# A change to a kernel

A Trainium2 kernel in raw Bass. Each change is traced through the code before it is run; then its result is given, and at the end why.

## The inputs

From the reference program:

~~~python
kernel_name = 'mk_adaln_d1_jaxref_r4_8b40f5'
~~~

The reference program's inputs, by name, type and shape:

~~~text
L0_attn_x: float32 [4, 1024, 256]
L0_attn_Wq: float32 [256, 256]
L0_attn_bq: float32 [256]
L0_attn_Wk: float32 [256, 256]
L0_attn_bk: float32 [256]
L0_attn_Wv: float32 [256, 256]
L0_attn_bv: float32 [256]
L0_ffn_gate_w: float32 [256, 8]
L0_ffn_dense_1_w: float32 [8, 1024, 256]
L0_ffn_dense_1_b: float32 [8, 1024]
L0_ffn_dense_2_w: float32 [8, 256, 512]
L0_ffn_dense_2_b: float32 [8, 256]
L0_c: float32 [4, 256]
L0_wmod: float32 [256, 1536]
~~~

## The kernel

This version passes the check below. Parts that the changes do not touch are left out, as marked.

~~~python
import math
from contextlib import ExitStack
import numpy as np
import concourse.bass as bass
from concourse import mybir
ALU = mybir.AluOpType
ACT = mybir.ActivationFunctionType
F32 = mybir.dt.float32
BF16 = mybir.dt.bfloat16
FP16 = mybir.dt.float16
I32 = mybir.dt.int32
U32 = mybir.dt.uint32
AX_X = mybir.AxisListType.X
P = 128
BATCH, SEQ, D = 4, 1024, 256
TOKENS = BATCH * SEQ
KD = D // P
EXPERTS, HID = 8, 512
KF = HID // P
TOP_K = 2
BLK = 512
NBLK = TOKENS // BLK
TPB = BLK // P
# ... lines 24 to 44 left out
HI, LO = 0, 1
SPLIT = ((HI, HI), (LO, HI), (HI, LO))
# ... lines 47 to 81 left out
def adaln_moe_kernel(nc, x, wqkv, bqkv, gate_w, w1, b1, w2, b2, c_t, wmod, dft, idft, ident, tri, iota, ramp, out):
# ... lines 83 to 91 left out
    with ExitStack() as ctx:
        def sb(name, shape, dt=F32):
            return ctx.enter_context(nc.sbuf_tensor(name, shape, dt))
        def sem(name):
            return ctx.enter_context(nc.semaphore(name))
        def sems(name, n):
            return [sem(f"{name}{i}") for i in range(n)]
        w1_sb = sb("w1_sb", [P, 2, EXPERTS * KD * 2 * HID], FP16)
        w_stage = sb("w_stage", [P, 2, WCH])
        ident_sb = sb("ident_sb", [P, P])
        ident_h = sb("ident_h", [P, P], FP16)
        ident_sw = sb("ident_sw", [P, P])
        ident_neg = sb("ident_neg", [P, P], FP16)
# ... lines 105 to 117 left out
            assert cursor[0] <= REGION, cursor
            return region[:, cursor[0] - n:cursor[0]]
        XS = 4
        x_sb = carve(XS * TPB * D).rearrange("p (s j d) -> p s j d", s=XS, j=TPB)
        n_sb = carve(TPB * D).rearrange("p (j d) -> p j d", j=TPB)
        h_t = carve(KD * BLK).rearrange("p (k n) -> p k n", k=KD)
        NB = BLK + TPB
        z_flat = carve(2 * 6 * NB)
        z = z_flat.rearrange("p (s c r n) -> p s c r n", s=2, c=3, r=2)
        sq = carve(6 * BLK).rearrange("p (c r n) -> p c r n", c=3, r=2)
        m_flat = carve(2 * 3 * NB)
        mag = m_flat.rearrange("p (s c n) -> p s c n", s=2, c=3)
        extra_at = cursor[0]
        den = carve(NB)
        rec = carve(NB)
        uk = carve(2 * NB).rearrange("p (r n) -> p r n", r=2)
        p_flat = carve(4 * NB)
        prod = p_flat.rearrange("p (a r n) -> p a r n", a=2, r=2)
        s_flat = carve(4 * BLK)
        s_run = s_flat.rearrange("p (s r n) -> p s r n", s=2, r=2)
        x2 = carve(TPB * D).rearrange("p (j d) -> p j d", j=TPB)
        h2_parts = carve(TPB * D).bitcast(FP16).rearrange("p (j a d) -> p j a d", j=TPB, a=2)
        h2_rows = h2_parts.rearrange("p j a d -> p (j a d)").bitcast(I32).rearrange("p (j d) -> p j d", j=TPB)
        mod_bc = carve(BATCH * 3 * D).rearrange("p (b m d) -> p b m d", b=BATCH, m=3)
        NF = 2 * P + 1
        w_spec = carve(3 * KD * NF).rearrange("p (c k f) -> p c k f", c=3, k=KD)
        idft_sb = carve(2 * D).rearrange("p (r d) -> p r d", r=2)
        idft_ga = carve(2 * D).rearrange("p (r d) -> p r d", r=2)
        gate_h = carve(KD * EXPERTS).bitcast(FP16).rearrange("p (a k e) -> p a k e", a=2, k=KD)
        tri_sb = carve(2 * P).rearrange("p (a n) -> p a n", a=2)
        bias_f = carve(9)
        sca_t = carve(4 * BATCH).rearrange("p (w k b) -> p w k b", w=2, k=KD)
        stats = carve(2 * TPB * 6).rearrange("p (w j s) -> p w j s", w=2, j=TPB)
        mv = carve(2 * TPB * 2).rearrange("p (w j s) -> p w j s", w=2, j=TPB)
        mv1 = carve(2 * TPB * 2).rearrange("p (s j a) -> p s j a", s=2, j=TPB)
        rstd = carve(3 * TPB).rearrange("p (w j) -> p w j", w=3)
        ny_run = carve(2 * TPB + 1)
        ny_g = carve(TPB)
        shift1 = carve(2 * TPB).rearrange("p (s j) -> p s j", s=2)
        eps_col = carve(1)
# ... lines 158 to 163 stand in the diff
        bq_sb = rec[:, 0:KD * 3].rearrange("p (k c) -> p k c", k=KD)
        c_sb = rec[:, 16:16 + KD * BATCH].rearrange("p (k b) -> p k b", k=KD)
        c_sig = rec[:, 32:32 + KD * BATCH].rearrange("p (k b) -> p k b", k=KD)
        c_silu = rec[:, 48:48 + KD * BATCH].rearrange("p (k b) -> p k b", k=KD)
        gate_sb = rec[:, 64:64 + KD * EXPERTS].rearrange("p (k e) -> p k e", k=KD)
        w_extra = region[:, extra_at:extra_at + 2 * WCH].rearrange("p (s n) -> p s n", s=2)
        x_last = w_spec.rearrange("p c k f -> p (c k f)")[:, 0:TPB * D].rearrange("p (j d) -> p j d", j=TPB)
        cursor[0] = 0
        w2_sb = carve(EXPERTS * KF * D).bitcast(FP16).rearrange("p (a n) -> p a n", a=2)
        xg_raw = carve(XG * SUB * ROW)
        xg = xg_raw.bitcast(FP16).rearrange("p (s u d) -> p s u d", s=XG, u=SUB)
        xg_rows = xg_raw.bitcast(I32).rearrange("p (s u d) -> p s u d", s=XG, u=SUB)
        xg_t = carve(2 * SUB * D).bitcast(FP16).rearrange("p (s c n) -> p s c n", s=2, c=2 * KD)
        gs = carve(SUB * HID).rearrange("p (f n) -> p f n", f=KF)
        vv = carve(2 * SUB * HID).rearrange("p (s f n) -> p s f n", s=2, f=KF)
        hid = carve(2 * SUB * HID).bitcast(FP16).rearrange("p (s a f n) -> p s a f n", s=2, a=2, f=KF)
        cursor[0] = max(cursor[0], extra_at + 2 * WCH)
        b1_t = carve(EXPERTS * 2 * KF).rearrange("p (e a q) -> p e a q", e=EXPERTS, a=2)
        b2_bc = carve(EXPERTS * D)
        y_sb = w_stage[:, 1, 0:2 * SUB * D].rearrange("p (s u d) -> p s u d", s=2, u=SUB)
        gather_idx = carve(SLOT_COLS).bitcast(I32)
        scatter_idx = carve(SLOT_COLS).bitcast(I32)
        te_word = carve(SIX + 1).bitcast(I32)
        second = carve(SLOT_COLS)
        pw_now = carve(2 * SUB).rearrange("p (s u) -> p s u", s=2)
        te_cmp = carve(TE * EXPERTS).rearrange("p (i e) -> p i e", e=EXPERTS)
        perm = carve(3 * SLOT_COLS).rearrange("p (a i) -> p a i", a=3)
        tile_e = carve(TE)
        words = carve(SIX + 1)
        spare = carve(SUB)
        pw_tmp = carve(2 * TILES).rearrange("p (a t) -> p a t", a=2)
        pw_row = carve(4 * TILES).rearrange("p (t a) -> p t a", a=4)
        assert cursor[0] <= extra_at + 2 * WCH + 8 * BLK
        cursor[0] = extra_at + 2 * WCH + 8 * BLK
        hi_hot = carve(SLOT_COLS * PCOLS // 2).bitcast(FP16).rearrange("p (i c) -> p i c", c=PCOLS)
        hi_val = carve(SLOT_COLS * PCOLS // 2).bitcast(FP16).rearrange("p (i c) -> p i c", c=PCOLS)
        PARTS = 4
        PC = PCOLS // PARTS
        in_part = carve(PCOLS // 2).bitcast(FP16)
        part_at = carve(PARTS)
# ... lines 204 to 206 left out
        lo_hot = carve(P * PCOLS // 2).bitcast(FP16).rearrange("p (i c) -> p i c", c=PCOLS)
        ramp_sb = carve((P + 1) * PCOLS // 2).bitcast(FP16)
# ... lines 209 to 213 left out
        keep = carve(EXPERTS * (C1 + 2) // 2).bitcast(BF16)[:, 0:EXPERTS * (C1 + 1)].rearrange("p (e c) -> p e c", e=EXPERTS)
        ahead = carve(EXPERTS * (C1 + 2) // 2).bitcast(BF16)[:, 0:EXPERTS * (C1 + 1)].rearrange("p (e c) -> p e c", e=EXPERTS)
        picked2 = carve(EXPERTS * (C2 + 2) // 2).bitcast(BF16)[:, 0:EXPERTS * (C2 + 1)].rearrange("p (e c) -> p e c", e=EXPERTS)
        keep2 = carve(EXPERTS * (C2 + 2) // 2).bitcast(BF16)[:, 0:EXPERTS * (C2 + 1)].rearrange("p (e c) -> p e c", e=EXPERTS)
        ahead2 = carve(EXPERTS * (C2 + 2) // 2).bitcast(BF16)[:, 0:EXPERTS * (C2 + 1)].rearrange("p (e c) -> p e c", e=EXPERTS)
        sel = carve(PCOLS * EXPERTS).rearrange("p (c e) -> p c e", e=EXPERTS)
        pick = carve(PCOLS)
        rank = carve(PCOLS)
        rank_i = carve(2 * PCOLS).bitcast(I32).rearrange("p (a c) -> p a c", a=2)
        lo16 = carve(PCOLS // 2).bitcast(FP16)
        hi16 = carve(PCOLS // 2).bitcast(FP16)
        small = carve(14 * EXPERTS).rearrange("p (a e) -> p a e", e=EXPERTS)
        base_b = carve(EXPERTS // 2).bitcast(BF16)
        odd_e, room = carve(SMALL), carve(1)
        odd_at = carve(SMALL * EXPERTS).rearrange("p (i e) -> p i e", e=EXPERTS)
        lift = lo_hot.rearrange("p i c -> p (i c)")[:, 0:2 * PCOLS * EXPERTS].bitcast(F32).rearrange(
            "p (e c) -> p e c", e=EXPERTS)
        pcol1 = carve(2)
        assert cursor[0] <= extra_at, (cursor, extra_at)
        ps = ctx.enter_context(nc.psum_tensor("ps", [P, 8, 512], F32))
        TP, OUT, ROT0 = 0, 2, 4
        def rot(item):
            return ps[:, ROT0 + place[item] % ROT, :]
        c_in, sca_in, wmod_in, wraw_in, bq_in, ident_in, const_in, bias_in, mod_out, mod_in = (sem(n) for n in (
            "c_in sca_in wmod_in wraw_in bq_in ident_in const_in bias_in mod_out mod_in").split())
        x_in = sems("x_in", XS)
        x2_out, h2_out = sem("x2_out"), sem("h2_out")
        x2_sum, x1_own = sem("x2_sum"), sem("x1_own")
        (sig_done, silu_done, sca_mm, sca_copied, sca_ready, pe_setup, act_setup, mod_mm, mod_copied, mod_ready, ga_ready,
         ln1_stats, ln1_agg, ln1_std, ln1_rstd, ln1_shift, n_ready, tp_done, ht_ready, z_mm, z_ready, sq_ready,
         mag_ready, root_ready, eps_ready, den_ready, all_ready, rec_ready, rkv_ready, rq_ready, uk_ready,
         prod_ready, scan_ready, uq_ready, x1_ready, g_ready, nymm, ny_out, ny_zero, ny_kvd,
         pre_mm, ny_done, row_mm, row_ready, idft_done, x2_ready, ln2_stats,
         ln2_agg, ln2_std, ln2_rstd, h2_mid, h2_ready, tp2_done, h2t_ready, gate_mm, gate_ready) = (
            sem(n) for n in (
                "sig_done silu_done sca_mm sca_copied sca_ready pe_setup act_setup mod_mm mod_copied mod_ready ga_ready "
                "ln1_stats ln1_agg ln1_std ln1_rstd ln1_shift n_ready tp_done ht_ready z_mm z_ready sq_ready "
                "mag_ready root_ready eps_ready den_ready all_ready rec_ready rkv_ready rq_ready uk_ready "
                "prod_ready scan_ready uq_ready x1_ready g_ready nymm ny_out ny_zero ny_kvd "
# ... lines 253 to 261 stand in the diff
        w_in = sems("w_in", 4)
        iota_in, gb_in = sem("iota_in"), sem("gb_in")
        w_lo = sems("w_lo", 2)
        lo_mm, w_hi, gate_split, h2_hi, h2_lo, hid_hi, y_mid = (sem(n) for n in (
            "lo_mm w_hi gate_split h2_hi h2_lo hid_hi y_mid").split())
        gathered = sems("gathered", XG)
        xgt, scattered = sems("xgt", 2), sems("scattered", 2)
        pw_set, pw_ready, gb_out, pw_out, spare_out = (sem(n) for n in (
            "pw_set pw_ready gb_out pw_out spare_out").split())
        (up_g, up_v, gs_ready, gs_clip, v_ready, h_ready, hid_ready, down_done,
         y_ready, b1_ready) = (sem(n) for n in (
            "up_g up_v gs_ready gs_clip v_ready h_ready hid_ready down_done "
            "y_ready b1_ready").split())
        block = ctx.enter_context(nc.Block())
        def bank_free(e, item):
            n = place[item] - ROT
            if n >= 0:
                kind, t, i = order[n]
                s, v = {"z": (z_ready, 6 * t + i + 1), "ny": (ny_out, 2 * t + 2), "pre": (ny_done, t + 1),
                        "lo": (w_lo[i % 4 // 2], 2 * t + i % 2 + 1),
                        "gate": (gate_ready, t + 1), "row": (row_ready, t + 1)}[kind]
                e.wait_ge(s, v)
        W1_CHUNKS = EXPERTS * KD * 2 * HID // WCH
        W_CHUNKS = W1_CHUNKS + EXPERTS * KF * D // WCH
        W2_ORDER = (0, 1, 4, 5, 6, 7, 2, 3)
        LAST = NBLK - 1
        def stage_of(n):
            return n % 2 + 2 * (n in (18, 19, 22, 23))
        def staged(n):
            return w_extra[:, n % 2, :] if stage_of(n) >= 2 else w_stage[:, n % 2, :]
        def arrivals(n):
            return n // 2 + 1 if n < 18 else {9: 1, 10: 10, 11: 2}[n // 2]
        def load_weights(sp, n):
            if n in (18, 19):
                sp.wait_ge(prod_ready, 2 * NBLK)
            elif n >= 20:
                sp.wait_ge(w_lo[n % 2], 2 * (n // 2 - 1))
            elif n >= 2:
                sp.wait_ge(w_lo[n % 2], 2 * (n // 2))
            at = (n if n < W1_CHUNKS else W2_ORDER[n - W1_CHUNKS]) * WCH
            src = (w1 if n < W1_CHUNKS else w2)[:, at:at + WCH]
            sp.dma_start(staged(n), src).then_inc(w_in[stage_of(n)], 16)
        def parts_of(n):
            if n < W1_CHUNKS:
                return [w1_sb[:, a, n * WCH:(n + 1) * WCH] for a in (HI, LO)]
            at = W2_ORDER[n - W1_CHUNKS] * WCH
            return [w2_sb[:, a, at:at + WCH] for a in (HI, LO)]
        @block.sync
        def _(sp):
# ... lines 311 to 332 left out
                if t != 2 and b < BATCH:
                    sp.wait_ge(gb_in, 16 * (b // 2 + 1))
                    gain = gb_bc[:, b % 2, :].bitcast(I32).unsqueeze(1).to_broadcast([P, SEQ // P, D])
                    sp.dma_start(hs_gb[b], gain).then_inc(gb_out, 16)
                if t == BATCH + 1:
                    sp.dma_start(out[TOKENS:OUT_ROWS, :].rearrange("(u p) d -> p u d", p=P), gb_bc[:, 0:SUB, :]).then_inc(spare_out, 16)
                if t + XS < NBLK:
                    sp.dma_start(x_sb[:, (t + XS) % XS], x_blk[t + XS]).then_inc(x_in[t % XS], 16)
                if t < LAST - 1:
                    for n in (2 * t + 6, 2 * t + 7):
                        load_weights(sp, n)
                else:
                    for n in (18, 19):
                        load_weights(sp, n)
                    sp.wait_ge(mag_ready, NBLK)
                    sp.dma_start(ramp_sb, ramp.partition_broadcast(P)).then_inc(ramp_in, 16)
                    for n in (20, 21):
                        load_weights(sp, n)
                sp.wait_ge(h2_lo, t + 1)
                sp.dma_start(hs_blk[t], h2_rows).then_inc(h2_out, 16)
            sp.wait_ge(l_x2, 2)
            sp.dma_start(out_blk[LAST], x_last).then_inc(x2_out, 16)
            sp.wait_ge(idft_done, NBLK)
            sp.dma_start(b1_t.rearrange("p e a q -> p (e a q)"), b1).then_inc(bias_in, 16)
            sp.dma_start(b2_bc, b2.partition_broadcast(P)).then_inc(bias_in, 16)
            sp.wait_ge(l_lo, 2)
            sp.dma_start(hs_blk[LAST], h2_rows).then_inc(h2_out, 16)
            sp.wait_ge(pw_ready, 1)
            sp.dma_start(hs_pw, pw_row.rearrange("p t a -> p (t a)").bitcast(I32).rearrange("p (t a) -> p t a", a=4)
                         ).then_inc(pw_out, 16)
            for n in (22, 23):
                load_weights(sp, n)
            for t in range(2, MOE_TILES):
                sp.wait_ge(gathered[t % XG], moved(t, XG))
                sp.wait_ge(up_v, 2 * (t - 1))
                for u in range(subs(t)):
                    sp.dma_start_transpose(xg_t[:, t % 2, :, u * P:(u + 1) * P], xg[:, t % XG, u, 0:2 * D]
                                           ).then_inc(xgt[t % 2], 16)
            for t in range(MOE_TILES - 2, MOE_TILES):
# ... lines 372 to 377 stand in the diff
                    for kd in range(KD):
                        for ke in range(KD):
                            mm = pe.matmul(ps[:, c * KD + kd, 0:NF], wraw[:, c, ke, kd * P:(kd + 1) * P],
                                           dft_sb[:, ke, :], start=(ke == 0), stop=(ke == KD - 1))
                        mm.then_inc(pe_setup, 1)
                scale_columns()
            def bias_products():
                pe.wait_ge(bq_in, 32)
                for r in range(3):
                    for ke in range(KD):
                        lhs = dft_sb[:, ke, r * P:(r + 1) * P] if r < 2 else alt_rep
                        mm = pe.matmul(ps[:, 6, 3 * r:3 * r + 3], lhs, bq_sb[:, ke, :],
                                       start=(ke == 0), stop=(ke == KD - 1))
                mm.then_inc(pe_setup, 1)
            def scale_columns():
                pe.wait_ge(sca_in, 16)
                pe.wait_ge(silu_done, 1)
                for w in range(2):
                    for kd in range(KD):
                        for ke in range(KD):
                            at = w * D + kd * P
                            mm = pe.matmul(ps[:, 7, (w * KD + kd) * BATCH:(w * KD + kd + 1) * BATCH],
                                           wmod_sb[:, ke, at:at + P], c_silu[:, ke, :],
                                           start=(ke == 0), stop=(ke == KD - 1))
                mm.then_inc(sca_mm, 1)
            def modulation_rows():
                pe.wait_ge(wmod_in, 16)
                for half in range(2):
                    for ke in range(KD):
                        mm = pe.matmul(ps[0:BATCH, OUT + half, :], c_silu[:, ke, :],
                                       wmod_sb[:, ke, (2 + 2 * half) * D:(4 + 2 * half) * D],
                                       start=(ke == 0), stop=(ke == KD - 1))
                    mm.then_inc(mod_mm, 1)
            def transpose_rows(src, t, done):
                for k in range(KD):
                    for j in range(TPB):
                        mm = pe.transpose(ps[:, TP + k, j * P:(j + 1) * P], src[:, j, k * P:(k + 1) * P],
                                          ident_sb[:])
                    mm.then_inc(done, 1)
# ... lines 417 to 459 left out
            def gate_rows(t):
                pe.wait_ge(h2_lo, t + 1)
                pe.wait_ge(ht_ready, KD * min(t + 4, NBLK))
                for k in range(KD):
                    bank = ps[:, TP + k, :].bitcast(FP16)
                    for a in (HI, LO):
                        for j in range(TPB):
                            mm = pe.transpose(bank[:, a * BLK + j * P:a * BLK + (j + 1) * P],
                                              h2_parts[:, j, a, k * P:(k + 1) * P], ident_h[:])
                    mm.then_inc(tp2_done, 1)
            def gate(t):
                pe.wait_ge(h2t_ready, KD * (t + 1))
                bank_free(pe, ("gate", t, 0))
                for j in range(TPB):
                    n = 0
                    for k in range(KD):
                        cols = h_t[:, k, :].bitcast(FP16)
                        for xa, wa in SPLIT:
                            mm = pe.matmul(rot(("gate", t, 0))[:, j * EXPERTS:(j + 1) * EXPERTS],
                                           cols[:, xa * BLK + j * P:xa * BLK + (j + 1) * P], gate_h[:, wa, k, :],
# ... lines 480 to 482 left out
            def low_piece(t, i):
# ... lines 484 to 489 left out
                pe.matmul(rot(("lo", t, i)), ident_neg[:], parts_of(n)[HI][:, at:at + BLK],
                          start=False, stop=True).then_inc(lo_mm, 1)
            def low_weights(t):
                for i in range(4):
# ... lines 494 to 497 left out
                    pe.matmul(ps[:, TP + i % 2, :], ident_sw[:], staged(n)[:, at:at + BLK], start=True, stop=False)
                    pe.matmul(ps[:, TP + i % 2, :], ident_neg[:], parts_of(n)[HI][:, at:at + BLK],
# ... lines 500 to 506 left out
            def inverse(t):
# ... lines 508 to 511 left out
                for j in range(TPB):
                    cols = ps[:, OUT + j // 2, (j % 2) * D:(j % 2 + 1) * D]
                    if t == LAST:
                        pe.matmul(cols, ident_sb[:], x_sb[:, t % XS, j, :], start=True, stop=False)
# ... lines 516 to 518 left out
                    pe.matmul(cols, prod[:, 0, RE, j * P:(j + 1) * P], idft_ga[:, RE, :], start=(t < LAST), stop=False)
# ... lines 520 to 522 left out
                    mm = pe.matmul(cols, prod[:, 0, IM, j * P:(j + 1) * P], idft_ga[:, IM, :], start=False, stop=True)
# ... lines 524 to 526 left out
            def rank_totals():
                pe.wait_ge(late_ready, 1)
                pe.wait_ge(row_ready, NBLK)
                pe.matmul(rot(("row", LAST, 0))[:, 0:EXPERTS], tri_b[:, 1, :], ahead2[:, :, C2],
                          start=True, stop=True).then_inc(late_mm, 1)
            def rank_all():
                pe.wait_ge(w_lo[1], 2 * NBLK + 2)
                pe.wait_ge(base_ready, 1)
                bank = rot(("lo", NBLK, 3)).rearrange("p (e c) -> p e c", e=EXPERTS)
                for at, n, hot, before in ((0, C1, picked, ahead), (C1, C2, picked2, ahead2)):
                    cols = bank[:, :, at:at + n]
                    pe.matmul(cols, tri_b[:, 0, :], hot[:, :, 1:n + 1], start=True, stop=False)
                    pe.matmul(cols, tri_b[:, 1, :], before[:, :, 0:n], start=False, stop=False)
                    mm = pe.matmul(cols, tri_b[0:1, 1, :], base_b[0:1, :].unsqueeze(2).to_broadcast([1, EXPERTS, n]),
                                   start=False, stop=True)
                mm.then_inc(rank_mm, 1)
            def last_rows(h):
                pe.wait_ge(l_lo, h + 1)
                for k in range(KD):
                    bank = ps[:, TP + k, :].bitcast(FP16)
                    for a in (HI, LO):
                        for j in (2 * h, 2 * h + 1):
                            mm = pe.transpose(bank[:, a * BLK + j * P:a * BLK + (j + 1) * P],
                                              h2_parts[:, j, a, k * P:(k + 1) * P], ident_h[:])
                    mm.then_inc(l_tp, 1)
            def last_gate(h):
                pe.wait_ge(l_ht, KD * (h + 1))
                bank_free(pe, ("gate", LAST, 0))
                for j in (2 * h, 2 * h + 1):
                    n = 0
                    for k in range(KD):
                        cols = h_t[:, k, :].bitcast(FP16)
                        for xa, wa in SPLIT:
                            mm = pe.matmul(rot(("gate", LAST, 0))[:, j * EXPERTS:(j + 1) * EXPERTS],
                                           cols[:, xa * BLK + j * P:xa * BLK + (j + 1) * P], gate_h[:, wa, k, :],
                                           start=(n == 0), stop=(n == 3 * KD - 1))
                            n += 1
                mm.then_inc(l_gate, 1)
            def place_pairs():
                pe.wait_ge(l_x2, 2)
                for c in range(PCOLS):
                    q = c // PC
                    if c % PC == 0:
                        pe.wait_ge(lo_made, q + 1)
                        pe.wait_ge(row_made, q + 1)
# ... lines 572 to 581 stand in the diff
                    modulation_rows()
                    project(1)
                    low_piece(0, 0)
                elif t == 0:
                    transform(1)
                    nyquist_sums(0)
                    nyquist_cols(1)
                    nyquist_row(0)
                    low_piece(1, 0)
                    low_piece(1, 1)
                    inverse(0)
                    low_piece(1, 2)
                    low_piece(1, 3)
                    continue
                elif t + 1 < NBLK:
                    project(t + 1)
                    transform(t + 1)
                    low_piece(t + 1, 0)
                    nyquist_cols(t + 1)
                else:
                    low_piece(t + 1, 0)
                if t >= 2:
                    gate_rows(t - 2)
                low_piece(t + 1, 1)
                if t >= 0:
                    nyquist_sums(t)
                if t >= 2:
                    gate(t - 2)
                low_piece(t + 1, 2)
                if t >= 0:
                    nyquist_row(t)
                low_piece(t + 1, 3)
                if t >= 0:
                    inverse(t)
            gate_rows(LAST - 1)
            gate(LAST - 1)
            for h in range(2):
                last_rows(h)
                last_gate(h)
            rank_totals()
# ... lines 622 to 626 left out
            YB, GV = 2, 4
            def first_rows(t):
                pe.wait_ge(gathered[t], 16 * SUB)
                bank = ps[:, 3 - t, :].bitcast(FP16)
                for u in range(SUB):
                    for c in range(2 * KD):
                        mm = pe.transpose(bank[:, c * MT + u * P:c * MT + (u + 1) * P], xg[:, t, u, c * P:(c + 1) * P],
                                          ident_h[:])
                mm.then_inc(first_tp, 1)
            def up(t, s, e, landed, between=None, wide=MT):
                if landed is None:
                    pe.wait_ge(first_x, t + 1)
                else:
                    pe.wait_ge(xgt[s], landed)
                for half in range(2):
                    for a, freed, done in ((0, gs_ready, up_g), (1, v_ready, up_v)):
                        if not isinstance(t, int) or t >= 1:
                            pe.wait_ge(freed, 2 * t + half - 1)
                        for f in (2 * half, 2 * half + 1):
                            n = 0
                            for k in range(KD):
                                for wa in (HI, LO):
                                    w = w1_sb[:, wa, bass.ds(e * (KD * 2 * HID) + (k * 2 + a) * HID + f * P, P)]
                                    for xa in (HI, LO)[:2 - wa]:
                                        mm = pe.matmul(ps[:, GV + 2 * half + a, (f % 2) * MT:(f % 2) * MT + wide], w,
                                                       xg_t[:, s, xa * KD + k, 0:wide],
                                                       start=(n == 0), stop=(n == 3 * KD - 1))
                                        n += 1
                        mm.then_inc(done, 1)
                    if half == 0 and between is not None:
                        between()
            def down(t, s, e, parts=SUB):
                pe.wait_ge(hid_ready, t + 1)
                if not isinstance(t, int):
                    pe.wait_ge(y_ready, SUB * (t - 1))
                elif t >= 2:
                    pe.wait_ge(y_ready, col_of(t - 1))
                for u in range(parts):
                    n = 0
                    for k in range(KF):
                        for wa in (HI, LO):
                            w = w2_sb[:, wa, bass.ds(e * (KF * D) + k * D, D)]
                            for xa in (HI, LO)[:2 - wa]:
                                mm = pe.matmul(ps[:, YB + s, u * D:(u + 1) * D], hid[:, s, xa, k, u * P:(u + 1) * P], w,
                                               start=(n == 0), stop=(n == 3 * KF - 1))
                                n += 1
                mm.then_inc(down_done, 1)
            def experts(n):
                word = pe.value_load(te_word[0:1, bass.ds(n, 1)], min_val=0, max_val=8 ** (XG + 1) - 1)
                return [word >> (3 * m) & 7 for m in range(XG + 1)]
            def six_turns(n, first=False):
                e = experts(n)
                for m in range(XG):
                    t = XG * n + m
                    up(t + 1, (m + 1) % 2, e[m + 1], None if first and m == 0 else 16 * SUB * (3 * n + (m + 1) // 2))
# ... lines 682 to 688 stand in the diff
            six_turns(0, first=True)
            with pe.Fori(1, ROUNDS) as n:
                six_turns(n)
            for t in range(XG * ROUNDS, MOE_TILES):
                if t % XG == 0:
                    e = experts(t // XG)
                if t + 1 < MOE_TILES:
                    up(t + 1, (t + 1) % 2, e[t % XG + 1], moved(t + 1, 2, 2), wide=P * subs(t + 1))
                down(t, t % 2, e[t % XG], parts=subs(t))
        @block.scalar
        def _(act):
            nc.scalar.dma_start(c_sb, c_t).then_inc(c_in, 16)
            nc.scalar.dma_start(dft_sb, dft[:, :, 0:NF]).then_inc(wraw_in, 16)
            nc.scalar.dma_start(ident_sb[:], ident).then_inc(ident_in, 16)
            nc.scalar.dma_start(alt_rep, tri[:, 3, :]).then_inc(bq_in, 16)
            nc.scalar.dma_start(bq_sb, bqkv).then_inc(bq_in, 16)
            nc.scalar.dma_start(idft_sb, idft).then_inc(const_in, 16)
            nc.scalar.dma_start(gate_sb, gate_w).then_inc(const_in, 16)
            nc.scalar.dma_start(tri_sb, tri[:, 0:2, :]).then_inc(const_in, 16)
            nc.scalar.dma_start(iota_all[:], iota).then_inc(iota_in, 16)
            act.wait_ge(c_in, 16)
            nc.scalar.activation(c_sig, c_sb, ACT.Sigmoid).then_inc(sig_done, 1)
            def weight_in(n):
                act.wait_ge(pe_setup, n + 1)
                nc.scalar.activation(w_spec[:, n // KD, n % KD, :], ps[:, n, 0:NF], ACT.Copy).then_inc(act_setup, 1)
            def scales_in():
                act.wait_ge(sca_mm, 1)
                nc.scalar.activation(sca_t.rearrange("p w k b -> p (w k b)"), ps[:, 7, 0:4 * BATCH],
                                     ACT.Copy).then_inc(sca_copied, 1)
            def bias_in_columns():
                act.wait_ge(pe_setup, 7)
                nc.scalar.activation(bias_f, ps[:, 6, 0:9], ACT.Copy).then_inc(act_setup, 1)
            def modulation_rows():
                for half in range(2):
                    act.wait_ge(mod_mm, half + 1)
                    nc.scalar.activation(mod_rows[:, 2 * half:2 * half + 2, :],
                                         ps[0:BATCH, OUT + half, :].rearrange("b (m d) -> b m d", m=2),
                                         ACT.Copy).then_inc(mod_copied, 1)
            def project(t):
                act.wait_ge(ln1_agg, TPB * (t + 1))
# ... lines 729 to 738 left out
            def spectra(t):
# ... lines 740 to 742 left out
                for k in range(KD):
# ... lines 744 to 748 left out
                    nc.scalar.activation(h_t[:, k, :], ps[:, TP + k, :], ACT.Identity,
                                         bias=sca_t[:, 0, k, b:b + 1],
                                         scale=sca_t[:, 1, k, b:b + 1]).then_inc(ht_ready, 1)
            def evacuate(t):
# ... lines 753 to 759 left out
                for c in range(3):
# ... lines 761 to 769 left out
                    nc.scalar.activation(sq[:, c], z[:, t % 2, c, :, 0:BLK], ACT.Square).then_inc(sq_ready, 1)
# ... lines 771 to 777 left out
                cols = rot(("ny", t, 0))[:, 0:3 * TPB].rearrange("p (j c) -> p c j", j=TPB)
                nc.scalar.activation(mag[:, t % 2, :, BLK:NB], cols, ACT.Square).then_inc(ny_out, 1)
                nc.scalar.activation(z[:, t % 2, :, RE, BLK:NB], cols, ACT.Copy).then_inc(ny_out, 1)
# ... lines 781 to 787 left out
            def gate_rows(t):
                for k in range(KD):
# ... lines 790 to 792 left out
                    nc.scalar.activation(h_t[:, k, :].bitcast(FP16), ps[:, TP + k, :].bitcast(FP16),
# ... lines 794 to 799 left out
            def residual(t):
# ... lines 801 to 803 left out
                nc.scalar.activation(x2, ps[:, OUT:OUT + 2, :].rearrange("p a (j d) -> p (a j) d", d=D),
                                     ACT.Copy).then_inc(x2_ready, 1)
            def split_rows(t):
# ... lines 807 to 812 left out
                nc.scalar.activation(h2_parts[:, :, HI, :], x2, ACT.Copy).then_inc(h2_hi, 1)
            def split_weights(n):
# ... lines 815 to 819 left out
                nc.scalar.activation(parts_of(n)[HI], staged(n), ACT.Copy, scale=SW).then_inc(w_hi, 1)
# ... lines 821 to 826 left out
            def low_weights(t):
                act.wait_ge(g_ready, 2 * NBLK)
                for i in range(4):
                    act.wait_ge(lo_mm, 4 * t + i + 1)
                    nc.scalar.activation(parts_of(2 * t + i // 2)[LO][:, (i % 2) * BLK:(i % 2 + 1) * BLK],
                                         ps[:, TP + i % 2, :], ACT.Copy).then_inc(w_lo[i // 2], 1)
            def last_residual(h):
                act.wait_ge(l_idft if h == 0 else idft_done, 1 if h == 0 else NBLK)
                act.wait_ge(nymm, NBLK)
                nc.scalar.activation(x_last[:, 2 * h:2 * h + 2, :],
                                     ps[:, OUT + h, :].rearrange("p (j d) -> p j d", d=D), ACT.Copy).then_inc(l_x2, 1)
# ... lines 838 to 841 left out
            def last_split(h):
# ... lines 843 to 845 left out
                nc.scalar.activation(h2_parts[:, 2 * h:2 * h + 2, HI, :], x2[:, 2 * h:2 * h + 2, :],
                                     ACT.Copy).then_inc(l_hi, 1)
            def last_rows(h):
                for k in range(KD):
                    act.wait_ge(l_tp, KD * h + k + 1)
                    both = [v.bitcast(FP16).rearrange("p (a n) -> p a n", a=2)[:, :, h * 2 * P:(h + 1) * 2 * P]
                            for v in (h_t[:, k, :], ps[:, TP + k, :])]
                    nc.scalar.activation(both[0], both[1], ACT.Copy).then_inc(l_ht, 1)
            def last_gate(h):
                act.wait_ge(l_gate, h + 1)
                at = LAST * TPB + 2 * h
                cols = rot(("gate", LAST, 0))[:, 2 * h * EXPERTS:(2 * h + 2) * EXPERTS]
                nc.scalar.activation(gates[:, at:at + 2, :], cols.rearrange("p (j e) -> p j e", j=2),
                                     ACT.Copy, scale=1.0 / (SX * SW)).then_inc(l_gates, 1)
            def first_rows(t):
                act.wait_ge(first_tp, t + 1)
                nc.scalar.activation(xg_t[:, t].rearrange("p c n -> p (c n)"), ps[:, 3 - t, :].bitcast(FP16),
                                     ACT.Copy).then_inc(first_x, 1)
# ... lines 864 to 952 left out
            def gate_half(t, e, between=None, wide=MT):
                for half in range(2):
                    act.wait_ge(up_g, 2 * t + half + 1)
                    if half == 0 and (not isinstance(t, int) or t >= 1):
                        act.wait_ge(h_ready, t)
                    for f in range(2):
                        ins = nc.scalar.activation(gs[:, 2 * half + f, 0:wide], ps[:, 4 + 2 * half, f * MT:f * MT + wide],
                                                   ACT.Gelu_apprx_sigmoid, scale=1.0 / SUP,
                                                   bias=b1_t[:, bass.ds(e, 1), 0, 2 * half + f])
                    ins.then_inc(gs_ready, 1)
                    if half == 0 and between is not None:
                        between()
            def high(t, s, wide=MT):
                act.wait_ge(h_ready, t + 1)
                if not isinstance(t, int) or t >= 2:
                    act.wait_ge(down_done, t - 1)
                nc.scalar.activation(hid[:, s, HI, :, 0:wide], vv[:, s, :, 0:wide], ACT.Copy,
                                     scale=SH / SUP).then_inc(hid_hi, 1)
            def experts(n):
                word = act.value_load(te_word[0:1, bass.ds(n, 1)], min_val=0, max_val=8 ** (XG + 1) - 1)
                return [word >> (3 * m) & 7 for m in range(XG + 1)]
            def six_turns(n):
                e = experts(n)
                for m in range(XG):
                    t = XG * n + m
                    gate_half(t + 1, e[m + 1])
                    high(t + 1, (m + 1) % 2)
            act.wait_ge(tiles_ready, 4)
            act.wait_ge(bias_in, 16 * 2)
            e = experts(0)
            first_rows(0)
            gate_half(0, e[0], between=lambda: first_rows(1))
            high(0, 0)
            six_turns(0)
            with act.Fori(1, ROUNDS) as n:
                six_turns(n)
            for t in range(XG * ROUNDS, MOE_TILES - 1):
                if t % XG == 0:
                    e = experts(t // XG)
                gate_half(t + 1, e[t % XG + 1], wide=P * subs(t + 1))
                high(t + 1, (t + 1) % 2, wide=P * subs(t + 1))
# ... lines 994 to 999 stand in the diff
            dve.wait_ge(sig_done, 1)
            V.tensor_tensor(c_silu, c_sb, c_sig, ALU.mult).then_inc(silu_done, 1)
            dve.wait_ge(silu_done, 1)
            def gate_parts():
                dve.wait_ge(ident_in, 16)
                dve.wait_ge(const_in, 48)
                V.tensor_tensor(tri_b[:, 0, :], tri_sb[:, 0, :], ident_sb[:], ALU.subtract)
                V.tensor_copy(tri_b[:, 1, :], tri_sb[:, 1, :])
                V.tensor_copy(ident_h[:], ident_sb[:]).then_inc(gate_split, 1)
                V.tensor_scalar(ident_sw[:], ident_sb[:], SW, None, ALU.mult).then_inc(gate_split, 1)
                V.tensor_scalar(ident_neg[:], ident_sb[:], -1.0, None, ALU.mult).then_inc(gate_split, 1)
                V.tensor_scalar(gate_sb, gate_sb, SW, None, ALU.mult).then_inc(gate_split, 1)
                dve.wait_ge(gate_split, 4)
                V.tensor_copy(gate_h[:, HI], gate_sb).then_inc(gate_split, 1)
                dve.wait_ge(gate_split, 5)
                V.tensor_tensor(gate_h[:, LO], gate_sb, gate_h[:, HI], ALU.subtract).then_inc(gate_split, 1)
            def scale_columns():
                dve.wait_ge(sca_copied, 1)
                V.tensor_scalar(sca_t[:, 1], sca_t[:, 1], 1.0, None, ALU.add).then_inc(sca_ready, 1)
            def modulation():
                dve.wait_ge(mod_copied, 2)
                V.memset(z[:, 1, :, IM, BLK:NB], 0.0).then_inc(ny_zero, 1)
                g = mod_rows[:, 0::3, :]
                V.tensor_scalar(mod_tmp, g, 0.0, 2.0, ALU.is_ge, ALU.mult).then_inc(mod_ready, 1)
                dve.wait_ge(mod_ready, 1)
                V.scalar_tensor_tensor(out=g, in0=g, scalar=-1.0, in1=g, op0=ALU.mult,
                                       op1=ALU.max).then_inc(mod_ready, 1)
                V.tensor_scalar(mod_rows[:, 2, :], mod_rows[:, 2, :], 1.0, SX, ALU.add, ALU.mult).then_inc(mod_ready, 1)
                V.tensor_scalar(mod_rows[:, 1, :], mod_rows[:, 1, :], SX, None, ALU.mult).then_inc(mod_ready, 1)
                dve.wait_ge(mod_ready, 2)
                V.tensor_scalar(g, g, 0.25, None, ALU.max).then_inc(mod_ready, 1)
                dve.wait_ge(mod_ready, 5)
                V.scalar_tensor_tensor(out=g, in0=mod_tmp, scalar=-1.0, in1=g, op0=ALU.add,
                                       op1=ALU.mult).then_inc(mod_ready, 1)
            def moments(src, w, t, s_stats, s_agg, mvt):
                for j in range(TPB):
                    V.bn_stats(stats[:, w, j, :], src[:, j, :]).then_inc(s_stats, 1)
                dve.wait_ge(s_stats, TPB * (t + 1))
                for j in range(TPB):
                    V.bn_aggr(mvt[:, j, :], stats[:, w, j, :]).then_inc(s_agg, 1)
# ... lines 1040 to 1106 left out
            def magnitudes(t):
                dve.wait_ge(sq_ready, 3 * (t + 1))
                V.tensor_tensor(mag[:, t % 2, :, 0:BLK], sq[:, :, RE, :], sq[:, :, IM, :], ALU.add).then_inc(mag_ready, 1)
            def low_rows(t):
                dve.wait_ge(h2_hi, t + 1)
                V.tensor_tensor(h2_parts[:, :, LO, :], x2, h2_parts[:, :, HI, :], ALU.subtract).then_inc(h2_lo, 1)
# ... lines 1113 to 1146 left out
            def last_low(h):
                dve.wait_ge(l_hi, h + 1)
                V.tensor_tensor(h2_parts[:, 2 * h:2 * h + 2, LO, :], x2[:, 2 * h:2 * h + 2, :],
                                h2_parts[:, 2 * h:2 * h + 2, HI, :], ALU.subtract).then_inc(l_lo, 1)
# ... lines 1151 to 1167 left out
            def low_hot(first, last):
                n = last - first
                V.tensor_tensor(lo_hot[:, :, first:last], ramp_i[:, :, first:last],
                                lo16[:, first:last].unsqueeze(1).to_broadcast([P, P, n]), ALU.is_equal
                                ).then_inc(lo_made, 1)
# ... lines 1173 to 1237 left out
            picks(C1, PCOLS, picked2, keep2, ahead2).then_inc(late_ready, 1)
            count, pairs, odd, pairs_f, odd_f, upto, odds, first, before, lift_e, from_e, at_e = (
                small[:, i, :] for i in range(12))
            dve.wait_ge(late_mm, 1)
# ... lines 1242 to 1261 left out
            dve.wait_ge(rank_mm, 1)
# ... lines 1263 to 1278 left out
            for q in range(PARTS):
# ... lines 1280 to 1282 left out
                V.tensor_tensor(hi_hot[:, :, part], ramp_i[:, 0:SLOT_COLS, part],
                                hi16[:, part].unsqueeze(1).to_broadcast(wide), ALU.is_equal).then_inc(hi_made, 1)
                dve.wait_ge(hi_made, q + 1)
                V.tensor_tensor(hi_val[:, :, part], hi_hot[:, :, part],
                                in_part[:, part].unsqueeze(1).to_broadcast(wide), ALU.mult).then_inc(row_made, 1)
# ... lines 1288 to 1305 left out
            spots = ps[:, OUT, 0:PARTS * SLOT_COLS].rearrange("p (q i) -> p q i", q=PARTS)
# ... lines 1307 to 1339 left out
            def hidden(t, s, e, wide=MT):
                for half in range(2):
                    dve.wait_ge(up_v, 2 * t + half + 1)
                    for f in range(2):
                        ins = V.tensor_scalar(vv[:, s, 2 * half + f, 0:wide], ps[:, 5 + 2 * half, f * MT:f * MT + wide],
# ... lines 1345 to 1353 left out
            def low(t, s, wide=MT):
                dve.wait_ge(hid_hi, t + 1)
                V.scalar_tensor_tensor(out=hid[:, s, LO, :, 0:wide], in0=vv[:, s, :, 0:wide], scalar=SH / SUP,
                                       in1=hid[:, s, HI, :, 0:wide], op0=ALU.mult, op1=ALU.subtract).then_inc(hid_ready, 1)
            def rows_out(t, s, q, e, free, parts=SUB):
# ... lines 1359 to 1365 left out
                for u in range(parts):
                    V.scalar_tensor_tensor(out=y_sb[:, s, u, :], in0=ps[:, 2 + s, u * D:(u + 1) * D],
# ... lines 1368 to 1401 left out
        def _(pool):
            G = nc.gpsimd
            def low_rows(t):
                pool.wait_ge(h2_hi, t + 1)
                G.tensor_tensor(h2_parts[:, :, LO, :], x2, h2_parts[:, :, HI, :], ALU.subtract).then_inc(h2_lo, 1)
# ... lines 1407 to 1429 left out
            def gather(t, u):
                at = col_of(t) + u
                if t >= XG:
                    if t - XG < 2:
                        pool.wait_ge(first_tp, t - XG + 1)
# ... lines 1435 to 1521 left out
~~~

## The check

Each version is built for the chip and then run in the instruction-level simulator with its race detector on. The run must end, and the outputs must be finite and agree with the reference within bounds. A version can fail by a data race, a semaphore race, a deadlock, NaN or inf, wrong values, a read of memory that it has not written, or a refusal by the build. The simulator fills memory that was never written with NaN and refuses most reads of bytes that still belong to an earlier tile.

## Change 1, to the kernel above

~~~diff
--- before.py
+++ after.py
@@ -158,6 +158,7 @@
         wmod_sb = z_flat[:, 6 * NB:6 * NB + 6 * BLK].rearrange("p (k n) -> p k n", k=KD)
         mod_rows = h2_rows.bitcast(F32).rearrange("p j d -> p (j d)")[0:BATCH, :].rearrange("b (m d) -> b m d", m=4)
         mod_tmp = s_flat[0:BATCH, 0:2 * D].rearrange("b (m d) -> b m d", m=2)
+        warm = sq.rearrange("p c r n -> p (c r n)")[:, 0:(P + BLK) // 2].bitcast(FP16)
         wraw = m_flat[:, 0:3 * KD * D].rearrange("p (c k d) -> p c k d", c=3, k=KD)
         dft_sb = uk[:, :, :].rearrange("p r n -> p (r n)")[:, 0:KD * NF].rearrange("p (k f) -> p k f", k=KD)
         alt_rep = den[:, 0:P]
@@ -253,9 +254,9 @@
                 "pre_mm ny_done row_mm row_ready idft_done x2_ready ln2_stats "
                 "ln2_agg ln2_std ln2_rstd h2_mid h2_ready tp2_done h2t_ready gate_mm gate_ready").split())
         (route, w_exp, perm_mm, tiles_ready, w_sub, top_max, top_idx, ramp_in, early_ready, base_ready, late_ready,
-         late_mm, rank_mm, lo_made, hi_made, row_made, first_tp, first_x) = (
+         late_mm, rank_mm, lo_made, hi_made, row_made, first_tp, first_x, warm_set) = (
             sem(n) for n in ("route w_exp perm_mm tiles_ready w_sub top_max top_idx ramp_in early_ready base_ready "
-                             "late_ready late_mm rank_mm lo_made hi_made row_made first_tp first_x").split())
+                             "late_ready late_mm rank_mm lo_made hi_made row_made first_tp first_x warm_set").split())
         (l_idft, l_x2, l_stats, l_agg, l_std, l_rstd, l_mid, l_h2, l_hi, l_lo, l_tp, l_ht, l_gate, l_gates) = (
             sem(n) for n in ("l_idft l_x2 l_stats l_agg l_std l_rstd l_mid l_h2 l_hi l_lo l_tp l_ht "
                              "l_gate l_gates").split())
@@ -372,6 +373,9 @@
                 sp.wait_ge(scattered[t % 2], moved(t, 2))
         @block.tensor
         def _(pe):
+            def keep_warm(n, w, cols, bank):
+                for _ in range(n):
+                    pe.matmul(ps[:, bank, :], w, cols, start=True, stop=True)
             def transform_weights():
                 pe.wait_ge(wraw_in, 32)
                 for c in range(3):
@@ -572,10 +576,13 @@
                     mm = pe.matmul(ps[:, OUT, q * SLOT_COLS:(q + 1) * SLOT_COLS], lo_hot[:, :, c], hi_val[:, :, c],
                                    start=(c % PC == 0), stop=(c % PC == PC - 1))
                 mm.then_inc(perm_mm, 1)
+            pe.wait_ge(warm_set, 1)
+            keep_warm(18, warm[:, 0:P], warm[:, P:], 3)
             transform_weights()
             for t in range(-1, NBLK):
                 if t == -1:
                     project(0)
+                    keep_warm(3, warm[:, 0:P], warm[:, P:], 6)
                     bias_products()
                     transform(0)
                     nyquist_cols(0)
@@ -682,7 +689,9 @@
                     down(t, m % 2, e[m])
             pe.wait_ge(tiles_ready, 4)
             e = experts(0)
+            keep_warm(8, ident_h[:], w1_sb[:, HI, 0:BLK], GV + 1)
             first_rows(0)
+            keep_warm(3, ident_h[:], w1_sb[:, HI, 0:BLK], GV + 1)
             up(0, 0, e[0], None, between=lambda: first_rows(1))
             for i in range(2):
                 pe.wait_ge(w_lo[i], W_CHUNKS)
@@ -994,6 +1003,7 @@
         @block.vector
         def _(dve):
             V = nc.vector
+            V.memset(warm, 0.0).then_inc(warm_set, 1)
             V.memset(eps_col, EPS_LN)
             V.memset(ny_run[:, 0:1], 0.0)
             V.memset(z[:, 0, :, IM, BLK:NB], 0.0).then_inc(ny_zero, 1)
~~~

### Trace

1. The diff, hunk by hunk.
- Views: `warm` is the first 320 fp32 columns of `sq`, bitcast to 640 fp16 columns.
- Semaphores: `warm_set` is added to both the tuple and the name string.
- TensorE: helper `keep_warm(n, w, cols, bank)` issues n matmuls, start and stop both True, into all 512 columns of one PSUM bank.
- TensorE start: wait `warm_set >= 1`, 18 matmuls into bank 3, then `transform_weights()`. At t == -1, 3 matmuls go into bank 6 between `project(0)` and `bias_products()`.
- TensorE at the experts: 8 matmuls into bank `GV + 1` = 5 before `first_rows(0)` and 3 after it, with `ident_h` and `w1_sb[:, HI, 0:BLK]`.
- VectorE: its first instruction is now `V.memset(warm, 0.0).then_inc(warm_set, 1)`.

2. Shapes and legality. `(P + BLK) // 2` = (128 + 512) / 2 = 320 fp32, which is 640 fp16. `warm[:, 0:P]` is [128, 128] and `warm[:, P:]` is [128, 512]. `sq` holds 6 * 512 = 3072 fp32 columns, so the view fits. The output `ps[:, bank, :]` is 512 fp32 columns, exactly one bank, which the Trainium skill's PSUM page gives as the limit for a matmul. Both operands are fp16 in SBUF. The late calls use `ident_h` [128, 128] fp16 and 512 fp16 columns of `w1_sb`. The memset writes fp16 in SBUF, not PSUM, so the narrow-write rule does not apply. No SBUF is added.

3. Semaphore names. The tuple ended in `first_tp, first_x` and now has `warm_set` as its last name; the string gets the same name in the same place. Both have 19 entries. The only increment is the memset's and the only wait is `pe.wait_ge(warm_set, 1)`. The listed semaphores come to under the 256 on the core, of which some are reserved, even with `gathered` at XG entries. Could the wait hang? The memset is VectorE's first instruction and waits on nothing, so it does not.

4. Who else touches the `sq` bytes during setup? Offsets in fp32 columns: `x_sb` 0 to 4096, `n_sb` to 5120, `h_t` to 6144. `z_flat` is 12 * 516 = 6192 long, to 12336. `sq` is 12336 to 15408, and `warm` is 12336 to 12656.
`wmod_sb` spans `z_flat` columns 3096 to 6168, below 6192, so it stops before `sq`. `wraw` is in `m_flat` from 15408. `dft_sb` is in `uk`, `alt_rep` in `den`, `c_sb` and `gate_sb` in `rec`, `mod_rows` in `h2_rows`, `mod_tmp` in `s_flat`. None reaches `warm`.
The second layout, from `cursor[0] = 0`, starts with `w2_sb` at 0 to 8192 and then `xg` and its neighbours. These are used by late weight chunks and the expert phase, long after the t == -1 matmuls. Setup DMAs in the omitted sync lines cannot be read; every printed alias used in setup avoids the bytes.

5. First real write of `sq` against the last read of `warm`. ScalarE writes `sq[:, c]` with `ACT.Square` of `z[:, t % 2, c, :, 0:BLK]`. For t = 0 that z comes from the products of `transform(0)`, signalled by `z_mm`. `transform(0)` is issued after `keep_warm(3, ...)`, with `bias_products()` between.
Question: can ScalarE overwrite `warm` while the three matmuls stream it? The Trainium skill's TensorE page says that matmuls start and complete in program order, and only LDWEIGHTS is pulled ahead. The increment on a later matmul therefore implies the warm ones are finished, weight loads included. The exact wait in `evacuate` is omitted, but the z data itself does not exist earlier. The memset is ordered before the Square by the chain `warm_set`, TensorE, `z_mm`. The LDWEIGHTS of the first warm matmul cannot pass the memset, as the wait is in front of it.

6. Bank 3, 18 matmuls at start. These are the first TensorE instructions. `transform_weights` writes bank c * KD + kd: bank 3 at c = 1, kd = 1, with start=True for ke = 0 over `0:NF`, 257 columns. ScalarE reads bank 3 in `weight_in(3)` only after `pe_setup >= 4`, columns `0:NF` only. So the zeros in columns 257 to 511 are not read, and columns 0 to 256 are overwritten. `modulation_rows` later writes bank 3 with start=True. No other engine touches the bank before these matmuls finish.

7. Bank 6, 3 matmuls. Earlier setup writes are banks 0 to 5 and, in `scale_columns`, bank 7. `weight_in` reads n = 0 to 5 and `scales_in` reads bank 7. The first user of bank 6 is `bias_products`: `ps[:, 6, 3 * r:3 * r + 3]`, start at ke == 0. ScalarE reads `ps[:, 6, 0:9]` after `pe_setup >= 7`, which is the increment after those products. Could the warm matmuls wipe a sum? They precede the products in queue order and each is a closed group; the products clear the bits again with their own start. Could they land on a rotating item? The first z items come in `transform(0)`, after. `project(0)` has its body omitted; `transpose_rows` writes TP banks 0 and 1.

8. Bank 5 before the experts. Is anything still unread in a rotating bank 4 to 7? The issue order at the end is `low_piece(8, 1)`, `nyquist_sums(7)`, `gate(5)`, `low_piece(8, 2)`, `nyquist_row(7)`, `low_piece(8, 3)`, `gate(6)`, then the halves of `gate(7)`. With four banks, the last item on each is row 7, lo (8, 3), gate 6 and gate 7, provided `order` follows issue.
Row 7: `rank_totals` waits `row_ready >= NBLK`, reuses that bank, and VectorE reads it behind `late_mm`. Lo (8, 3): `rank_all` waits `w_lo[1] >= 2 * NBLK + 2`, reuses it, and VectorE reads it behind `rank_mm`. Gates 6 and 7 must be read out before tokens can be routed. VectorE's routing makes `hi_hot` and `hi_val`, then reads the spots in bank 2, then makes the tile words that `tiles_ready` announces.
`pe.wait_ge(tiles_ready, 4)` stands before the new calls, and `experts(0)` reads `te_word`, the result of that routing. So every reader of bank 5 is behind the wait. `low_weights` uses the TP banks and `place_pairs` uses bank 2, so neither involves bank 5. The omitted VectorE lines around the increments of `tiles_ready` cannot be checked.

9. The next users of bank 5. `first_rows(0)` writes bank 3 and `first_rows(1)` bank 2. `up(0)` half 0, a = 1 writes bank 5, `(f % 2) * MT` for f = 0, 1, each group opening with start=True. VectorE's `hidden` reads `ps[:, 5 + 2 * half, ...]` only after `up_v >= 1`, an increment on the last of those matmuls. The three matmuls after `first_rows(0)` come before that too. ScalarE's `gate_half` reads banks 4 and 6, so it does not collide.

10. Operands of the late matmuls. `ident_h` is written under `gate_split` and already used by the transposes in `gate_rows`. `w1_sb[:, HI, 0:512]` is half of chunk 0's HI part, written by `split_weights` on ScalarE (`w_hi`) and read by TensorE in `low_piece(0, 0)` as `parts_of(n)[HI]`. It is its own tensor outside `region`, is not rewritten later, and is only read by `up`. No unwritten bytes are read.

11. Neighbours. `first_tp` is incremented by the last transpose of `first_rows`, not by a warm matmul, so its counts are unchanged. `keep_warm` increments nothing, so `pe_setup` still reaches 6 and 7 at the same products. On VectorE, the memset's neighbour writes `eps_col`, disjoint from `sq`.

12. Weighing. No fault follows from any step. The riskiest access is the bank 5 write while rotating banks might still be in use; `pe.wait_ge(tiles_ready, 4)` closes it, since that count depends on the gates and on both rank products. Next is the reuse of `sq`, closed by in-order matmul completion before `z_mm`. The forecast is a pass, with a small remainder for omitted lines.

Verdict before the run: it passes the check (chance of passing: 93 in 100).

### Result

The version passed the check. It also gave the right result on a Trainium2 chip.

## Why change 1 passed

A near version failed with a data race:

~~~text
PsumBankConflict: PSUM bank conflict (core 0): PE WRITE(ps) and the earlier Activation READ(ps) both use PSUM bank 2, partitions 0-31, and nothing orders them: the earlier instruction is Activation instruction #18 and engine PE is only synchronized with Activation instructions through #17.
Prior Instruction I-8368 : ACT Activation wait:S[pe_setup]>=3 out=[dt.float32@region_set+30314:[[32840, 128], [1, 257]]] in=[dt.float32@ps_set+1024:[[4096, 128], [1, 257]], 0, 1, 0] func=ActivationFunctionType.Copy  update:S[act_setup]++1
[cut]
~~~

From that version to this one:

~~~diff
--- before.py
+++ after.py
@@ -583,5 +583,5 @@
                 if t == -1:
                     project(0)
-                    keep_warm(3, warm[:, 0:P], warm[:, P:], OUT)
+                    keep_warm(3, warm[:, 0:P], warm[:, P:], 6)
                     bias_products()
                     transform(0)
~~~

The tightest place is the three matmuls between `project(0)` and `bias_products()`. ScalarE may still be evacuating the setup banks there: `weight_in(n)` reads `ps[:, n, 0:NF]` for n = 0 to 5. `scales_in` reads bank 7. Bank 6 has no earlier reader. Its first reader is `bias_in_columns`, behind `act.wait_ge(pe_setup, 7)`, an increment that comes after the warm matmuls in the queue. So `keep_warm(3, warm[:, 0:P], warm[:, P:], 6)` needs no new wait, and `bias_products` rewrites its columns with a fresh start.

The near version differs only in writing `OUT`, bank 2. The message's read waits `pe_setup>=3`, starts at `ps_set+1024` (2 x 512 columns) and covers 257 columns: that is `weight_in(2)`. PE was synchronized with Activation only through #17, and this read is #18. The deciding rule is in the message: one bank, two engines, nothing ordering them. The Trainium skill's PSUM page also calls such an overlap a hardware error.

In the passing version the next printed PE write to bank 2 is `modulation_rows`, after `transform(0)`. The wait that orders it behind that read is likely among left-out lines.

The trace in hindsight. The forecast was right. Step 7 decided it: it lists the setup writes and reads by bank and finds bank 6 untouched before `bias_products`. Step 12 ranks the bank 5 write as riskiest; the near run shows that the bank choice in step 7 was the tight one. Recounts hold: `sq` at 12336 to 15408, `warm` 320 columns, 19 names, `up(0)` writing bank 5 behind `tiles_ready`.

Steps 4, 5, 7 and 8 rest partly on left-out lines: the sync setup DMAs, the wait in `evacuate`, the bodies of `project` and `transform`, and `order` with the `tiles_ready` increments. The pass settles these doubts as far as the race detector sees, and the chip run gave the right result.

To carry over. When dummy matmuls are put between setup phases, list for their bank every earlier access by ScalarE or VectorE, and every result still to be read, and find the TensorE wait that covers it; a bank with neither, whose matmuls all use one row tile, needs no new wait for the bank, though the operands may need one, as `warm` does.
